# A change to a kernel

A Trainium2 kernel in raw Bass. Each change is traced through the code before it is run; then its result is given, and at the end why.

## The inputs

From the reference program:

~~~python
kernel_name = 'mk_early_fusion_d4_tok_img768_r4_2c52f2'
~~~

The reference program's inputs, by name, type and shape:

~~~text
x: float32 [16, 3, 84, 84]
txt: float32 [16, 77, 192]
L0_tok_conv_w: float32 [192, 3, 16, 16]
L0_tok_conv_b: float32 [192]
L0_tok_pos_table: float32 [1024, 192]
L0_attn_W_qkv: float32 [576, 192]
L0_attn_b_qkv: float32 [576]
L0_ffn_ln1_g: float32 [192]
L0_ffn_ln1_b: float32 [192]
L0_ffn_qkv_w: float32 [192, 576]
L0_ffn_qkv_b: float32 [576]
L0_ffn_proj_w: float32 [192, 192]
L0_ffn_proj_b: float32 [192]
L0_ffn_ln2_g: float32 [192]
L0_ffn_ln2_b: float32 [192]
L0_ffn_gate_w: float32 [192, 8]
L0_ffn_w1: float32 [8, 192, 768]
L0_ffn_b1: float32 [8, 768]
L0_ffn_w2: float32 [8, 768, 192]
L0_ffn_b2: float32 [8, 192]
L1_attn_qkv_w: float32 [576, 192]
L1_attn_qkv_b: float32 [576]
L1_attn_ln_g: float32 [192]
L1_attn_ln_b: float32 [192]
L1_ffn_ln_gamma: float32 [192]
L1_ffn_ln_beta: float32 [192]
L1_ffn_router_w: float32 [192, 8]
L1_ffn_w1: float32 [8, 192, 768]
L1_ffn_w2: float32 [8, 768, 192]
L2_attn_W_q_lin: float32 [192, 192]
L2_attn_b_q_lin: float32 [192]
L2_attn_W_k_lin: float32 [192, 192]
L2_attn_b_k_lin: float32 [192]
L2_attn_W_v_lin: float32 [192, 192]
L2_attn_b_v_lin: float32 [192]
L2_attn_W_q_loc: float32 [192, 192]
L2_attn_b_q_loc: float32 [192]
L2_attn_W_k_loc: float32 [192, 192]
L2_attn_b_k_loc: float32 [192]
L2_attn_W_v_loc: float32 [192, 192]
L2_attn_b_v_loc: float32 [192]
L2_attn_W_out: float32 [192, 192]
L2_attn_b_out: float32 [192]
L2_attn_W_g1: float32 [576, 192]
L2_attn_b_g1: float32 [192]
L2_attn_W_g2: float32 [192, 192]
L2_attn_b_g2: float32 [192]
L2_attn_gamma1: float32 [192]
L2_attn_beta1: float32 [192]
L2_ffn_P: float32 [8, 192, 16]
L2_ffn_C: float32 [8, 64, 16]
L2_ffn_W1: float32 [8, 64, 16, 32]
L2_ffn_b1: float32 [8, 64, 32]
L2_ffn_W2: float32 [8, 64, 32, 16]
L2_ffn_b2: float32 [8, 64, 16]
L2_ffn_G1: float32 [128, 64]
L2_ffn_g1b: float32 [64]
L2_ffn_G2: float32 [64, 192]
L2_ffn_g2b: float32 [192]
L3_attn_w_attn: float32 [192, 576]
L3_attn_w_proj: float32 [192, 192]
L3_attn_b_proj: float32 [192]
L3_ffn_gate_weight: float32 [16, 192]
L3_ffn_Wg: float32 [16, 768, 192]
L3_ffn_Wu: float32 [16, 768, 192]
L3_ffn_Wd: float32 [16, 192, 768]
L3_ffn_Ws_g: float32 [384, 192]
L3_ffn_Ws_u: float32 [384, 192]
L3_ffn_Ws_d: float32 [192, 384]
~~~

## The kernel

This version passes the check below. Parts that the changes do not touch are left out, as marked.

~~~python
import math
from contextlib import ExitStack
import concourse.bass as bass
from concourse import mybir
B = 16
L = 102
NP = 25
D = 192
C = 2
K = D // C
H = 12
HD = D // H
# ... lines 13 to 15 left out
T = B * L
CONV_K = 6
GB = 4
G = B // GB
# ... lines 20 to 22 left out
E01 = 8
F = 768
FM = F // 128
NS = 8
# ... lines 27 to 43 left out
TILES = (2 * T + E01 * 127) // 128
# ... lines 45 to 89 left out
class Steps:
    def __init__(self, eng, sem, before=0):
        self.eng, self.sem, self.before, self.n = eng, sem, before, 0
    def done(self, ins):
        ins.then_inc(self.sem, 1)
        self.n += 1
    def wait(self):
        self.eng.wait_ge(self.sem, self.before + self.n)
SEM_BANK = 72
def fill(pe, g, bank, n):
    halves = g["pack_const"][:, 0:256].bitcast(BF16)
    for _ in range(n):
        pe.matmul(bank, halves[:, 0:128], halves[:, :], start=True, stop=True)
# ... lines 103 to 110 left out
        for sem in self.used:
# ... lines 112 to 114 left out
    def sb(self, name, shape, dt=F32):
        return self.stack.enter_context(self.nc.sbuf_tensor(f"{self.phase}_{name}", shape, dt))
    def sem(self, name):
        handle = self.nc.alloc_semaphore(f"{self.phase}_{name}", self.bank[len(self.used)])
        self.used.append(handle)
        return handle
def embed(nc, g, dram):
    with ExitStack() as stack:
# ... lines 123 to 133 left out
        ps = g["ps"]
        block = stack.enter_context(nc.Block())
        def moves(eng, first):
            eng.wait_ge(emb_ready, G)
            for j in range(first, first + 2):
                eng.dma_start(g["h"][0:NP, j:B:GB, :], emb[j * NP:(j + 1) * NP, :, :]).then_inc(moved, 16)
# ... lines 140 to 180 left out
class Norm:
# ... lines 182 to 185 left out
        self.moments = m.sb(name + "_moments", [L, 2, 2])
        self.shifted = m.sb(name + "_shifted", [L, times, 2])
        self.rstd = m.sb(name + "_rstd", [L, times, 2])
# ... lines 189 to 207 left out
    def pool(self, pool, i):
        pool.wait_ge(self.var_ready, i + 1)
        pool.tensor_tensor(self.rstd[:, :, :], self.shifted[:, :, :], self.neg_half, ALU.pow).then_inc(self.rstd_ready, 1)
def retention(nc, g, dram):
# ... lines 212 to 214 left out
    ps, h = g["ps"], g["h"]
    with ExitStack() as stack:
        m = Memory(nc, g, stack, "ret")
        stats = m.sb("stats", [L, GB, 6])
        moments = m.sb("moments", [L, 2, GB, 2])
        shifted = m.sb("shifted", [L, GB])
        rstd = m.sb("rstd", [L, GB])
# ... lines 222 to 335 left out
        def _(dve):
            steps = Batch(dve, dve_steps)
            def normalise(q):
# ... lines 339 to 344 left out
                dve.tensor_scalar(shifted[:, :], moments[:, q % 2, :, 1], EPS, None, ALU.add).then_inc(var_ready, 1)
                dve.wait_ge(rstd_ready, q + 1)
                for b in range(GB):
                    dve.tensor_scalar(z[:, q % 2, b, :], h[:, GB * q + b, :], moments[:, q % 2, b, 0:1],
                                      rstd[:, b:b + 1], ALU.subtract, ALU.mult).then_inc(z_ready, 1)
# ... lines 350 to 353 left out
            def values_kept(q, a):
                dve.wait_ge(v_ps, 2 * q + a + 1)
                dve.tensor_tensor(v[:, 2 * a:2 * a + 2, :], pair_bank(1, L)[:, 0:2 * D].rearrange("p (b d) -> p b d", b=2),
                                  w.at("bv").unsqueeze(1).broadcast_to([L, 2, D]), ALU.add).then_inc(v_ready, 1)
            def decayed(q):
                dve.wait_ge(s_ps, q + 1)
                dve.tensor_tensor(sT[:, :, :], pair_bank(2, L)[:, 0:NG].rearrange("p (b n) -> p b n", b=GB),
                                  w.at("decay").unsqueeze(1).broadcast_to([L, GB, L]), ALU.mult).then_inc(s_ready, 1)
# ... lines 362 to 373 left out
def softmax_attention(nc, g, phase, residual, mask=None, conv=False, project=True, dram=None, experts=None,
# ... lines 375 to 378 left out
    ps, h, x = g["ps"], g["h"], g.get("x")
    two_norms = residual != "plain"
# ... lines 381 to 385 left out
    with ExitStack() as stack:
# ... lines 387 to 688 left out
        def _(dve):
# ... lines 690 to 767 left out
            def divide(i, j, steps):
# ... lines 769 to 774 left out
                dve.tensor_tensor(into.rearrange("p (r t n) -> p t r n", r=RG, t=HT), heads[:, :, :, 0:HD],
                                  sums.unsqueeze(3).broadcast_to([L, HT, RG, HD]), ALU.mult).then_inc(o_ready, 1)
# ... lines 777 to 840 left out
class Batch:
    def __init__(self, eng, sem):
        self.eng, self.sem, self.n = eng, sem, 0
    def done(self, ins):
        ins.then_inc(self.sem, 1)
        self.n += 1
    def wait(self):
        self.eng.wait_ge(self.sem, self.n)
# ... lines 849 to 860 left out
def fusion_and_gates(nc, g, dram):
    w, wf = g["l2a"], g["l2f"]
    ident = g["const"].at("ident")
    ps, h, xT, o = g["ps"], g["h"], g["xT_all"], g["o_all"]
    with ExitStack() as stack:
# ... lines 866 to 880 left out
        moments = m.sb("moments", [L, B, 2])
        shifted = m.sb("shifted", [L, B])
        rstd = m.sb("rstd", [L, B])
# ... lines 884 to 887 left out
        kept = m.sb("kept", [L, B, NS, 8])
# ... lines 889 to 915 left out
        z_stored = [m.sem(f"z_stored{a}") for a in range(2)]
# ... lines 917 to 927 left out
        def four(q):
            return slice(q * GB, (q + 1) * GB)
# ... lines 930 to 935 left out
        def rows_of(c):
            return slice(64 * (c % 2), 64 * (c % 2 + 1))
        g_stores = (64, 32)
        def split(n):
            return n // GB % 2 == 0
        def split_before(n):
            return sum(split(k) for k in range(n))
# ... lines 943 to 946 left out
        def _(sp):
# ... lines 948 to 950 left out
            for c in range(G):
                there = four(c)
                sp.wait_ge(z2_ready, GB * (c + 1))
                sp.wait_ge(z3_ready, GB * (c + 1))
                for n, (p, q) in enumerate(PAIRS):
                    sp.dma_start(g["z_pairs"][:, n * NR:(n + 1) * NR, there, :].rearrange("s k b l -> s k (b l)"),
                                 z_parts[:, c % 2, q - 1, :, :]).then_inc(z_stored[c % 2], 16)
# ... lines 958 to 969 left out
                if c == 1:
                    for a in range(2):
                        sp.wait_ge(z_stored[a], 16 * len(PAIRS))
# ... lines 973 to 978 left out
            for a in range(2):
                sp.wait_ge(z_stored[a], 16 * len(PAIRS) * (G // 2))
# ... lines 981 to 985 left out
        def _(pool):
            pool.memset(lin_v[:, :, D:D + 1], 1.0).then_inc(ones_ready, 1)
            for t in range(B + 2):
                c, e = t // GB, t - 2
                if t % GB == 0 and c < G:
                    pool.wait_ge(var_ready, c + 1)
                    pool.tensor_tensor(rstd[:, four(c)], shifted[:, four(c)], g["const"].at("neg_half16")[:, 0:GB],
                                       ALU.pow).then_inc(rstd_ready, 1)
                n = t - 1
                if 0 <= n < B:
# ... lines 996 to 998 left out
                    pool.tensor_tensor(expo[:, :, :], score[:, n % 2, :, 0:NM], kept[:, n, :, 0:1].broadcast_to([L, NS, NM]),
                                       ALU.subtract).then_inc(below_ready, 1)
                if t < B:
                    pool.wait_ge(z2_ready, t + 1)
                    pool.tensor_tensor(z_parts[:, c % 2, 2, t % GB, :], z_left[:, :], z_parts[:, c % 2, 1, t % GB, :],
                                       ALU.subtract).then_inc(z3_ready, 1)
                if e >= 0 and split(e):
                    pool.wait_ge(g2_ready, split_before(e + 1))
                    pool.tensor_tensor(g_parts[:, e // GB // 2, 2, :, e % GB, :], g_left[:, :, :],
                                       g_parts[:, e // GB // 2, 1, :, e % GB, :], ALU.subtract).then_inc(g3_ready, 1)
        @block.tensor
        def _(pe):
# ... lines 1011 to 1042 left out
            def mix_transposes(q):
# ... lines 1044 to 1046 left out
                for n in range(2 * C):
                    if n >= 2:
                        if n == 2 and q + 1 < G:
                            pe.wait_ge(lin_x_ready, 4 * (q + 2))
                        fill(pe, g, ps[:, 1, 0, :], 4 if n == 2 else 2)
# ... lines 1052 to 1072 left out
            def fused_transposes(q):
                pe.wait_ge(gate_in, q + 1)
                fill(pe, g, ps[:, 0, 0, :], 10)
# ... lines 1076 to 1099 left out
            def shares(c, half):
# ... lines 1101 to 1107 left out
                for b in range(GB):
                    last = pe.matmul(gT_bank[rows_of(c), b * L:(b + 1) * L],
# ... lines 1110 to 1112 left out
            def step(t):
                biased, shared = (t - 6) // GB if t % GB == 2 else -1, (t - 8) // GB if t % GB == 0 else -1
                if 0 <= t < B:
                    if t % GB == 0:
                        if t // GB + 2 < G:
                            pe.wait_ge(lin_x_ready, 4 * (t // GB + 2) + 2)
                        fill(pe, g, ps[:, 1, 1, :], 10)
# ... lines 1120 to 1144 left out
                if t > B - GB:
                    fill(pe, g, ps[:, 1, 1, :], 4)
# ... lines 1147 to 1187 left out
        def _(act):
# ... lines 1189 to 1219 left out
            def biases(c, half):
                act.wait_ge(b2_ps, 2 * c + half + 1)
                act.activation(bias[rows_of(c), c // 2, half, :, :],
                               gT_bank[rows_of(c)].rearrange("p (b n) -> p b n", b=GB), ACT.Copy).then_inc(b2_ready, 1)
            def shares(c, half):
                act.wait_ge(share_ps, 2 * c + half + 1)
                act.activation(per_sum[rows_of(c), c // 2, half, :, :],
                               gT_bank[rows_of(c)].rearrange("p (b n) -> p b n", b=GB), ACT.Copy)\
                   .then_inc(share_ready, 1)
            def step(t):
# ... lines 1230 to 1243 left out
                if 0 <= t < B:
# ... lines 1245 to 1248 left out
                    if t >= 2 * GB and t % GB == 0:
                        act.wait_ge(z_stored[t // GB % 2], 16 * len(PAIRS) * (t // GB // 2))
# ... lines 1251 to 1262 left out
                if 0 <= n < B:
                    act.wait_ge(gT_ps, n + 1)
                    if split(n):
# ... lines 1266 to 1273 left out
                if 0 <= n < B and split(n):
# ... lines 1275 to 1298 left out
        def _(dve):
# ... lines 1300 to 1305 left out
            def values(q):
# ... lines 1307 to 1309 left out
                for n in range(2):
                    last = dve.tensor_tensor(lin_v[:, 2 * n:2 * n + 2, 0:D], pair_at(1, 1, n),
                                             w.at("lin_bv").unsqueeze(1).broadcast_to([L, 2, D]), ALU.add)
# ... lines 1313 to 1317 left out
            def lin_results(q):
                dve.wait_ge(lin_o_ps, q + 1)
                for n in range(2):
                    last = dve.tensor_scalar(lin_d[:, 2 * n:2 * n + 2].unsqueeze(2), pair_at(1, 1, n, D + 1)[:, :, D:D + 1],
# ... lines 1322 to 1328 left out
                for n in range(2):
                    last = dve.tensor_tensor(lin_o[:, 2 * n:2 * n + 2, :], pair_at(1, 1, n),
                                             lin_d[:, 2 * n:2 * n + 2].unsqueeze(2).broadcast_to([L, 2, D]), ALU.mult)
                last.then_inc(lin_o_ready, 1)
            def differences(q):
# ... lines 1334 to 1336 left out
                steps.done(dve.tensor_tensor(diff[:, :, :], lin_o[:, :, :], o[:, four(q), :], ALU.subtract))
            def based(q):
                steps.done(dve.tensor_tensor(h[:, four(q), :], h[:, four(q), :],
                                             w.at("bo").unsqueeze(1).broadcast_to([L, GB, D]), ALU.add))
            def gates(q):
# ... lines 1342 to 1344 left out
                for n in range(2):
                    last = dve.tensor_tensor(gate[:, 2 * n:2 * n + 2, :], pair_at(0, 0, n),
                                             w.at("bg2").unsqueeze(1).broadcast_to([L, 2, D]), ALU.add)
                last.then_inc(gate_in, 1)
            def fuse(q):
                dve.wait_ge(gate_open, q + 1)
                steps.wait()
                steps.done(dve.tensor_tensor(diff[:, :, :], diff[:, :, :], gate[:, :, :], ALU.mult))
                steps.wait()
                dve.tensor_tensor(gate[:, :, :], diff[:, :, :], o[:, four(q), :], ALU.add).then_inc(fused_ready, 1)
# ... lines 1355 to 1361 left out
            def spread_of(c):
# ... lines 1363 to 1366 left out
                for b in range(c * GB, (c + 1) * GB):
                    steps.done(dve.bn_aggr(moments[:, b, :], stats[:, b, :]))
                steps.wait()
                dve.tensor_scalar(shifted[:, four(c)], moments[:, four(c), 1], EPS, None, ALU.add).then_inc(var_ready, 1)
            def normed(n):
# ... lines 1372 to 1374 left out
                dve.tensor_scalar(z[:, n % GB, :], h[:, n, :], moments[:, n, 0:1], rstd[:, n:n + 1],
                                  ALU.subtract, ALU.mult).then_inc(z_ready, 1)
            def step(t):
# ... lines 1378 to 1380 left out
                if 0 <= n < B:
# ... lines 1382 to 1387 left out
                    dve.tensor_copy(kept[:, n, :, 0:KEEP], best[:, :, 0:KEEP]).then_inc(best_ready, 1)
                if 0 <= t < B:
# ... lines 1390 to 1393 left out
                    dve.tensor_tensor(z_left[:, :], sT_bank, z_parts[:, t // GB % 2, 0, t % GB, :], ALU.subtract)\
                       .then_inc(z1_left, 1)
                if 0 <= n < B:
# ... lines 1397 to 1399 left out
                    for k in range(NS):
                        last = dve.match_replace(marked[:, k, :], kept[:, n, k, :], score[:, n % 2, k, :], MARK)
                    steps.done(last)
                if 0 <= n < B:
# ... lines 1404 to 1407 left out
                    dve.scalar_tensor_tensor(chosen[:, n % 2, :, :], marked[:, :, 0:NM], MARK, expo[:, :, :],
                                             ALU.is_ge, ALU.mult).then_inc(chosen_ready, 1)
                e = t - 2
                if 0 <= e < B and split(e):
# ... lines 1412 to 1415 left out
                    dve.tensor_tensor(g_left[:, :, :], gT_split, g_parts[:, e // GB // 2, 0, :, e % GB, :], ALU.subtract)\
                       .then_inc(g1_left, 1)
                c = (t - 4) // GB
                if t % GB == 0 and 0 <= c < G:
                    mine = kept[:, four(c), :, :].rearrange("p b s k -> p (b s) k")
                    if c:
                        steps.wait()
                    dve.tensor_tensor(few[:, :, :], mine[:, :, 0:KEEP], mine[:, :, 0:1].broadcast_to([L, GB * NS, KEEP]),
                                      ALU.subtract).then_inc(few_ready, 1)
                c = (t - 6) // GB
                if t % GB == 2 and 0 <= c < G:
# ... lines 1427 to 1433 left out
                    for half in range(2):
                        mine = share[:, :].rearrange("p (b s) -> p b s", b=GB)[:, :, half * (NS // 2):(half + 1) * (NS // 2)]
                        last = dve.tensor_copy(wide[:, half, :, :].rearrange("p b (s k) -> p b s k", s=NS // 2),
                                               mine.unsqueeze(3).broadcast_to([L, GB, NS // 2, NR]))
# ... lines 1438 to 1440 left out
            steps.done(dve.memset(kept[:, :, :, KEEP:8], NEVER))
# ... lines 1442 to 1484 left out
def routed_experts(nc, g, dram, phase, pack, func, two_norms, sub_parts=False):
    w, const = g[pack], g["const"]
    ident, iota = const.at("ident"), const.at("iota")
    bias = "b2" in g["down_fields"][phase]
    ps, h, x = g["ps"], g["h"], g["x"]
    xs, ys = g["xs"], g["ys"]
    width = g["down_width"][phase]
    NE = B * E01
    with ExitStack() as stack:
        m = Memory(nc, g, stack, phase)
        neg_half = const.at("neg_half16")
        norms = 1 + two_norms
        stats = m.sb("stats", [L, B, 6])
        moments = m.sb("moments", [L, B, 2])
        shifted = m.sb("shifted", [L, norms, B])
        rstd = m.sb("rstd", [L, norms, B])
        z = g["rows_z"]
        xT = m.sb("xT", [K, C, B * L])
        logits = m.sb("logits", [L, B, E01])
        best = m.sb("best", [L, B, 8])
        place = m.sb("place", [L, B, 8], U32)
        placef = m.sb("placef", [L, B, 2])
        gap = m.sb("gap", [L, B])
# ... lines 1508 to 1513 stand in the diff
        held = m.sb("held", [L, E01])
        enough = m.sb("enough", [L, E01, 13])
        tiles_of = [m.sb(f"tiles_of{n}", [L, 4 + E01]) for n in range(2)]
        rank = m.sb("rank", [L, B, E01])
        where = m.sb("where", [L, B, 2, E01])
        slotf = m.sb("slotf", [L, B, 2])
        slot = g["slot"]
        split = m.sb("split", [L, 2, B * 2], U32)
        splitf = m.sb("splitf", [L, 2, B * 2])
        named = m.sb("named", [L, B * 2, 2, TILES], BF16)
        token_sums = m.sb("token_sums", [128, 2 * TILES])
        tokens = m.sb("tokens", [128, TILES], U32)
        passed = m.sb("passed", [1, TILES, E01])
        ownerf = m.sb("ownerf", [1, TILES])
        owner = m.sb("owner", [1, TILES], mybir.dt.int32)
        up = m.sb("up", [128, 3, F + F // 2])
        down = m.sb("down", [128, E01, width])
        xt = m.sb("xt", [128, 3, 2 * WIDE])
# ... lines 1532 to 1540 stand in the diff
        z_ready, xT_ps, xT_ready = m.sem("z_ready"), m.sem("xT_ps"), m.sem("xT_ready")
        logits_ps, gap_ready, ratio_ready = m.sem("logits_ps"), m.sem("gap_ready"), m.sem("ratio_ready")
        both_ready, count_ps, slot_ready = m.sem("both_ready"), m.sem("count_ps"), m.sem("slot_ready")
# ... lines 1544 to 1551 stand in the diff
        xtT_ps, xtT_ready = m.sem("xtT_ps"), m.sem("xtT_ready")
        hid_ps, hid_ready, y_ps, y_ready = m.sem("hid_ps"), m.sem("hid_ready"), m.sem("y_ps"), m.sem("y_ready")
        stored = [m.sem(f"stored{j}") for j in range(2)]
        if sub_parts:
# ... lines 1556 to 1562 left out
        def expert_of(eng, i):
            return eng.value_load(owner[0:1, i:i + 1], min_val=0, max_val=E01 - 1)
        def four(q):
            return slice(q * GB, (q + 1) * GB)
# ... lines 1567 to 1579 stand in the diff
                if i >= 3:
                    sp.wait_ge(hid_ps, 2 * (i - 2))
                sp.dma_start(up[:, i % 3, :],
                             dram[phase + "_up"][ds(expert_of(sp, i), 1)].rearrange("e p n -> p (e n)"))\
# ... lines 1584 to 1587 left out
            for e in range(E01):
# ... lines 1589 to 1593 left out
            sp.dma_start(rows[:, :, 0:D], z[:, 0:B, :]).then_inc(z_stored, 16)
            sp.dma_start(rows[:, :, D:2 * WIDE], z[:, 0:B, WIDE:D]).then_inc(z_stored, 16)
# ... lines 1596 to 1598 left out
            for i in range(TILES):
                if i + 3 < TILES:
# ... lines 1601 to 1603 left out
            store(TILES - 1)
            if sub_parts:
                sp.wait_ge(part_steps, 20)
            for j in range(2):
                sp.wait_ge(stored[j], 16 * ((TILES + 1 - j) // 2))
        @block.gpsimd
        def _(pool):
            for q in range(G):
                pool.wait_ge(var_ready, q + 1)
                pool.tensor_tensor(rstd[:, :, four(q)], shifted[:, :, four(q)],
# ... lines 1614 to 1619 stand in the diff
                if n == 0:
                    pool.wait_ge(raw_loaded, 16)
                elif n >= 4:
                    pool.wait_ge(part_steps, n - 3)
# ... lines 1624 to 1626 left out
                else:
                    pool.tensor_tensor(raw[:, quarter], raw[:, quarter], part, ALU.subtract).then_inc(part_steps, 1)
            for i in range(TILES):
# ... lines 1630 to 1637 left out
        def _(pe):
# ... lines 1639 to 1663 left out
            def down_products(i, expert):
                pe.wait_ge(hid_ready, 2 * (i + 1))
                if i >= 2:
                    pe.wait_ge(y_ready, i - 1)
                wd = down_at(expert, "w")
                for t in range(FM):
# ... lines 1670 to 1676 stand in the diff
                for b in range(GB):
                    pe.wait_ge(z_ready, q * GB + b + 1)
                    for c in range(C):
                        last = pe.transpose(z_bank(q, c)[:, b * L:(b + 1) * L], z[:, q * GB + b, c * K:(c + 1) * K],
                                            ident[0:L, 0:L])
                last.then_inc(xT_ps, 1)
            def gate_products(q):
                pe.wait_ge(xT_ready, q + 1)
                for b in range(GB):
                    for c in range(C):
                        last = pe.matmul(logits_at(q)[:, b * E01:(b + 1) * E01],
                                         xT[:, c, (q * GB + b) * L:(q * GB + b + 1) * L],
                                         w.at("gate", C)[:, c, :], start=(c == 0), stop=(c == C - 1))
                last.then_inc(logits_ps, 1)
            turn_rows(0)
# ... lines 1692 to 1707 stand in the diff
            pe.wait_ge(tokens_ready, 1)
            fill(pe, g, ps[:, 0, 0, :], 12)
            pe.wait_ge(owner_ready, 1)
            pe.wait_ge(down_loaded, 16 * E01)
            transposes(0)
            for i in range(TILES):
                up_products(i)
                if i + 1 < TILES:
# ... lines 1716 to 1718 left out
            down_products(TILES - 1, expert_of(pe, TILES - 1))
        @block.scalar
        def _(act):
# ... lines 1722 to 1729 left out
            if bias:
                act.wait_ge(owner_ready, 1)
                act.wait_ge(down_loaded, 16 * E01)
            for i in range(TILES):
# ... lines 1734 to 1749 left out
        def _(dve):
            steps = Batch(dve, dve_steps)
            source = h if two_norms else x
            def spread_of(q):
                for b in range(q * GB, (q + 1) * GB):
                    steps.done(dve.bn_stats(stats[:, b, :], source[:, b, :]))
                steps.wait()
                for b in range(q * GB, (q + 1) * GB):
                    steps.done(dve.bn_aggr(moments[:, b, :], stats[:, b, :]))
                steps.wait()
                last = dve.tensor_scalar(shifted[:, 0, four(q)], moments[:, four(q), 1], EPS, None, ALU.add)
                if two_norms:
                    last = dve.tensor_scalar(shifted[:, 1, four(q)], moments[:, four(q), 1], 1.0 + EPS, EPS * EPS,
                                             ALU.mult, ALU.add)
                last.then_inc(var_ready, 1)
            def scaled(q):
                dve.wait_ge(rstd_ready, q + 1)
# ... lines 1767 to 1779 stand in the diff
                steps.wait()
                for b in range(q * GB, (q + 1) * GB):
                    last = dve.max(best[:, b, :], logits[:, b, :])
                steps.done(last)
                steps.wait()
                for b in range(q * GB, (q + 1) * GB):
                    last = dve.max_index(place[:, b, :], best[:, b, :], logits[:, b, :])
                steps.done(last)
            for n in range(2):
                dve.memset(before[n][:, 0:8, :], 0.0)
                steps.done(dve.memset(tiles_of[n][:, 0:4], 0.0))
            spread_of(0)
            for q in range(G):
# ... lines 1793 to 1805 stand in the diff
            steps.wait()
            steps.done(dve.tensor_tensor(picked[:, :, :, :].rearrange("p b k e -> p (b k) e"),
                                         iota[:, 0:E01].unsqueeze(1).broadcast_to([L, 2 * B, E01]),
                                         placef[:, :, :].rearrange("p b k -> p (b k)").unsqueeze(2)
                                         .broadcast_to([L, 2 * B, E01]), ALU.is_equal))
# ... lines 1811 to 1817 left out
            steps.done(dve.tensor_tensor(share[:, 1, 0:B], share[:, 0, 0:B], ratio[:, :], ALU.mult))
# ... lines 1819 to 1825 left out
            steps.done(dve.tensor_scalar(held[:, :], before[0][:, 8 + B - 1, :], 1.0 / 128, None, ALU.mult))
# ... lines 1827 to 1829 left out
            steps.done(dve.tensor_tensor(enough[:, :, :], held[:, :].unsqueeze(2).broadcast_to([L, E01, 13]),
                                         iota[:, 0:13].unsqueeze(1).broadcast_to([L, E01, 13]), ALU.is_gt))
            steps.wait()
            steps.done(dve.tensor_reduce(tiles_of[0][:, 4:4 + E01], enough[:, :, :], AX.X, ALU.add))
            for n, far in enumerate((1, 2, 4)):
                steps.wait()
                steps.done(dve.tensor_tensor(tiles_of[(n + 1) % 2][:, 4:4 + E01], tiles_of[n % 2][:, 4:4 + E01],
                                             tiles_of[n % 2][:, 4 - far:4 + E01 - far], ALU.add))
            steps.wait()
            steps.done(dve.scalar_tensor_tensor(rank[:, :, :],
                                                tiles_of[1][:, 3:3 + E01].unsqueeze(1).broadcast_to([L, B, E01]), 128.0,
                                                rank[:, :, :], ALU.mult, ALU.add))
            steps.wait()
            for k in range(2):
                last = dve.tensor_tensor(where[:, :, k, :], picked[:, :, k, :], rank[:, :, :], ALU.mult)
# ... lines 1845 to 1847 left out
                                         where[:, :, :, :].rearrange("p b k e -> p (b k) e"), AX.X, ALU.add))
            steps.wait()
            dve.tensor_copy(slot[:, :], slotf[:, :, :].rearrange("p b k -> p (b k)")).then_inc(slot_ready, 1)
            dve.wait_ge(slot_ready, 1)
# ... lines 1852 to 1859 stand in the diff
            dve.tensor_tensor(named[:, :, 0, :], at_tile[:, :, :],
# ... lines 1861 to 1870 stand in the diff
            steps.wait()
            steps.done(dve.tensor_reduce(ownerf[:, :], passed[:, :, :], AX.X, ALU.add))
            steps.wait()
            steps.done(dve.tensor_scalar(ownerf[:, :], ownerf[:, :], float(E01 - 1), None, ALU.min))
# ... lines 1875 to 1877 left out
            dve.tensor_copy(token_sums[:, :], ps[:, 1, 2, 0:2 * TILES]).then_inc(sums_kept, 1)
            dve.wait_ge(sums_kept, 1)
            dve.scalar_tensor_tensor(tokens[:, :], token_sums[:, 0:TILES], float(L), token_sums[:, TILES:2 * TILES],
                                     ALU.mult, ALU.add).then_inc(tokens_ready, 1)
            def rows_turned(i):
# ... lines 1883 to 1885 left out
                for c in range(C):
                    last = dve.tensor_scalar(xtT[:, i % 2, c, :], turned(i)[:, c * 128:(c + 1) * 128],
                                             w.at("wide_g")[:, c:c + 1], w.at("wide_b")[:, c:c + 1], ALU.mult, ALU.add)
# ... lines 1889 to 1901 left out
            if bias:
                dve.wait_ge(owner_ready, 1)
                dve.wait_ge(down_loaded, 16 * E01)
            for i in range(TILES):
                if i + 1 < TILES:
# ... lines 1907 to 1913 stand in the diff
def sub_down_load(eng, dram, k, tile, sem):
    first = 4 * (k // 2) + k % 2
    eng.dma_start(tile[:, :, :, :].rearrange("p s t r -> p s (t r)"),
                  dram["sub_down"].rearrange("p (s n) -> p s n", s=NS)[:, first:first + 3:2, :]).then_inc(sem, 16)
def sub_part_loads(eng, g, half, k, z_tile, g_tile, sem):
    first, there = 4 * (k // 2) + k % 2, slice(half * HALF, (half + 1) * HALF)
    eng.dma_start(z_tile[:, :, :, :], g["z_pairs"][first:first + 3:2, :, there, :].rearrange("s k b l -> k s b l"))\
       .then_inc(sem, 16)
    for a in range(3):
        for n in range(2):
            rows = 64 * (k % 2) + 32 * n
            eng.dma_start(g_tile[32 * a:32 * (a + 1), n, :, :],
                          g["g_parts"][a, rows:rows + 32, k // 2, half * HALF:half * HALF + GB, :])\
               .then_inc(sem, 16)
def sub_experts(nc, g, dram):
    w = g["l2f"]
    ps, h = g["ps"], g["h"]
    gates, kept, group, ring, ahead = 3, 4, 4, 8, 8
# ... lines 1932 to 1935 left out
    with ExitStack() as stack:
# ... lines 1937 to 1946 left out
        hidden = m.sb("hidden", [128, kept, 2, NG])
# ... lines 1948 to 1969 left out
        def _(sp):
            def parts(half, k):
                sub_part_loads(sp, g, half, k, zs[half][k], gs[half][k], parts_loaded[half][k])
            def whole_gates(n):
# ... lines 1974 to 1978 left out
                sp.dma_start(whole[:, n % ahead, :, :].rearrange("p c n -> p (c n)"),
                             g["g_whole"][row:row + 4, r, half, :, :].rearrange("e c n -> e (c n)").unsqueeze(0)
                             .broadcast_to([32, 4, 3 * NG]))\
# ... lines 1982 to 1996 left out
        def _(pe):
# ... lines 1998 to 2052 left out
            for p in range(pairs):
# ... lines 2054 to 2057 left out
                elif p >= 3:
                    second(p // 2 - 1)
            second(groups - 1)
            fill(pe, g, ps[:, 0, 2, :], 8)
# ... lines 2062 to 2069 left out
        def _(act):
            for p, (half, r, odd, t, pair) in enumerate(order):
                s = 4 * r + 2 * pair + odd
                act.wait_ge(up_ps, p + 1)
                if p >= kept:
                    act.wait_ge(gated_ready, 2 * ((p - kept) // 2) + 1 + pair)
                    if not pair:
                        act.wait_ge(late_ready, (p - kept) // 2 + 1)
                act.activation(hidden[:, p % kept, :, :], ps[:, 0, 2 * (p % 2):2 * (p % 2) + 2, 0:NG],
# ... lines 2079 to 2086 left out
        def _(pool):
            for q in range(G):
                four = slice(q * GB, (q + 1) * GB)
                pool.tensor_tensor(h[:, four, :], h[:, four, :], w.at("g2b").unsqueeze(1).broadcast_to([L, GB, D]), ALU.add)\
                    .then_inc(based, 1)
            for n in range(groups):
# ... lines 2093 to 2095 left out
                pool.tensor_tensor(gated[:, (4 * n + 1) % ring, :], hidden[:, 2 * n % kept, 1, :], whole[:, n % ahead, 0, :],
                                   ALU.mult).then_inc(late_ready, 1)
        @block.vector
        def _(dve):
            def add_sums(n):
# ... lines 2101 to 2105 left out
                dve.tensor_tensor(part, part, per_sum[:, half, r, :, :], ALU.mult).then_inc(comb_ready, 1)
            for n in range(groups):
                dve.wait_ge(hid_ready, 2 * n + 1)
                dve.wait_ge(gate_ps, n + 1)
                dve.tensor_tensor(gated[:, 4 * n % ring, :], hidden[:, 2 * n % kept, 0, :], gate_bank(n),
                                  ALU.mult).then_inc(gated_ready, 1)
# ... lines 2112 to 2116 left out
                dve.tensor_tensor(gated[:, at:at + 2, :], hidden[:, (2 * n + 1) % kept, :, :], whole[:, n % ahead, 1:3, :],
                                  ALU.mult).then_inc(gated_ready, 1)
# ... lines 2119 to 2125 left out
def chosen_feed_forward(nc, g, dram, out):
    w = g["l3f"]
    ident = g["const"].at("ident")
    ps, h = g["ps"], g["h"]
# ... lines 2130 to 2132 left out
    with ExitStack() as stack:
# ... lines 2134 to 2137 left out
        moments = m.sb("moments", [L, B, 2])
        shifted = m.sb("shifted", [L, B])
        rstd = m.sb("rstd", [L, B])
# ... lines 2141 to 2219 left out
        def _(pe):
# ... lines 2221 to 2236 left out
            fill(pe, g, ps[:, 1, 3, :], 24)
            for q in range(G):
# ... lines 2239 to 2241 left out
                else:
                    fill(pe, g, ps[:, 1, 3, :], 8)
# ... lines 2244 to 2266 left out
            fill(pe, g, ps[:, 0, 3, :], 24)
# ... lines 2268 to 2316 left out
            fill(pe, g, ps[:, 1, 2, :], 24)
# ... lines 2318 to 2362 left out
        def _(pool):
            for q in range(G):
                four = slice(q * GB, (q + 1) * GB)
                pool.wait_ge(var_ready, q + 1)
                pool.tensor_tensor(rstd[:, four], shifted[:, four], g["const"].at("neg_half16")[:, four], ALU.pow)\
                    .then_inc(rstd_ready, 1)
            for q in range(G):
                for t in range(SM):
# ... lines 2371 to 2373 left out
                    pool.tensor_tensor(hidden[:, q % 2, t, :], act_gate[:, q % 2, t, :], act_up[:, q % 2, t, :],
                                       ALU.mult).then_inc(hidden_ready, 1)
# ... lines 2376 to 2401 left out
        def _(dve):
            norms = Batch(dve, norm_steps)
            def group_moments(q):
                four = range(q * GB, (q + 1) * GB)
                for b in four:
                    norms.done(dve.bn_stats(stats[:, b, :], h[:, b, :]))
                norms.wait()
                for b in four:
                    norms.done(dve.bn_aggr(moments[:, b, :], stats[:, b, :]))
                norms.wait()
                dve.tensor_scalar(shifted[:, q * GB:(q + 1) * GB], moments[:, q * GB:(q + 1) * GB, 1], EPS, None, ALU.add)\
                   .then_inc(var_ready, 1)
            def normalised(q):
                dve.wait_ge(rstd_ready, q + 1)
                for b in range(q * GB, (q + 1) * GB):
                    dve.tensor_scalar(x[:, b, :], h[:, b, :], moments[:, b, 0:1], rstd[:, b:b + 1],
                                      ALU.subtract, ALU.mult).then_inc(z_ready, 1)
# ... lines 2419 to 2447 left out
            def keep_larger(far, own, other, into):
# ... lines 2449 to 2462 left out
                steps.done(dve.tensor_tensor(at(ahead), v0, v1, ALU.subtract))
                steps.done(dve.tensor_tensor(at(between), p0, p1, ALU.subtract))
# ... lines 2465 to 2468 left out
                steps.done(dve.scalar_tensor_tensor(at(ahead), at(ahead), 2.0 ** 126, at(between), ALU.mult, ALU.subtract))
                steps.wait()
                steps.done(dve.scalar_tensor_tensor(at(ahead), at(ahead), 0.0, at(between), ALU.is_gt, ALU.mult))
                steps.wait()
                steps.done(dve.tensor_tensor(at0, at(ahead), p1, ALU.add))
                if far is not None:
                    steps.done(dve.tensor_tensor(at1, p0, at(ahead), ALU.subtract))
# ... lines 2476 to 2491 left out
            steps.done(dve.tensor_tensor(apart[:, :, :], front, later[:, :, :], ALU.subtract))
            steps.wait()
            steps.done(dve.tensor_tensor(apart[:, :, :], apart[:, :, :], first[:, :, :], ALU.mult))
# ... lines 2495 to 2497 left out
            def weighted(e):
# ... lines 2499 to 2501 left out
                for a in range(2):
                    last = dve.tensor_scalar(part[:, e % 2, a, :], part_bank(e)[:, a * D:(a + 1) * D],
                                             chosen_score[:, a, e:e + 1], None, ALU.mult)
                last.then_inc(part_ready, 1)
            for e in range(E3):
                for t in range(FM):
# ... lines 2508 to 2511 left out
                    dve.tensor_tensor(expert_hidden[:, e % 2, t, :, :].rearrange("p a n -> p (a n)"),
                                      expert_gate[:, n % 4, :], up_bank(n)[:, 2 * L:4 * L], ALU.mult).then_inc(up_used, 1)
# ... lines 2514 to 2516 left out
def build(nc, dram, out):
    with ExitStack() as stack, ExitStack() as to_layer_1, ExitStack() as to_sub_experts:
        g = {"h": stack.enter_context(nc.sbuf_tensor("h", [L, B + PADS, D], F32)),
             "ps": stack.enter_context(nc.psum_tensor("ps", [128, 2, 4, 512], F32)),
# ... lines 2521 to 2538 left out
        g["ys"] = nc.dram_tensor("slots_out", [TILES * 128, D], F32).ap()
# ... lines 2540 to 2597 left out
    steps = np.arange(L)
# ... lines 2599 to 2702 left out
~~~

## The check

Each version is built for the chip and then run in the instruction-level simulator with its race detector on. The run must end, and the outputs must be finite and agree with the reference within bounds. A version can fail by a data race, a semaphore race, a deadlock, NaN or inf, wrong values, a read of memory that it has not written, or a refusal by the build. The simulator fills memory that was never written with NaN and refuses most reads of bytes that still belong to an earlier tile.

## Change 1, to the kernel above

~~~diff
--- before.py
+++ after.py
@@ -1508,6 +1508,8 @@
         ratio = m.sb("ratio", [L, B])
         total = m.sb("total", [L, B])
         share = g["share"]
+        if two_norms:
+            more, below = m.sb("more", [L, B]), m.sb("below", [L, B])
         picked = m.sb("picked", [L, B, 2, E01])
         both = m.sb("both", [L, B, E01])
         before = [m.sb(f"before{n}", [L, 8 + B, E01]) for n in range(2)]
@@ -1532,9 +1534,9 @@
         xtT = m.sb("xtT", [128, 2, 2, 128])
         hidden = m.sb("hidden", [128, 2, FM, 128])
         y = m.sb("y", [128, 2, D])
-        at_row = x[:, 0:B, :].rearrange("p b d -> p (b d)")[:, 0:B * 128].bitcast(BF16)\
+        at_row = z[:, 0:B, :].rearrange("p b d -> p (b d)")[:, 0:B * 128].bitcast(BF16)\
                                    .rearrange("p (n r) -> p n r", n=2 * B)
-        at_tile = x[:, 0:B, :].rearrange("p b d -> p (b d)")[:, B * 128:B * 128 + B * TILES].bitcast(BF16)\
+        at_tile = z[:, 0:B, :].rearrange("p b d -> p (b d)")[:, B * 128:B * 128 + B * TILES].bitcast(BF16)\
                                     .rearrange("p (n i) -> p n i", n=2 * B)
         dve_steps = m.sem("dve_steps")
         var_ready, rstd_ready = m.sem("var_ready"), m.sem("rstd_ready")
@@ -1544,8 +1546,9 @@
         owner_ready = m.sem("owner_ready")
         x_loaded, earlier = g["x_loaded"], g["earlier_moves"][phase]
         z_stored, at_row_ready, named_ready = m.sem("z_stored"), m.sem("at_row_ready"), m.sem("named_ready")
+        h_kept = m.sem("h_kept")
         tokens_ps, tokens_ready = m.sem("tokens_ps"), m.sem("tokens_ready")
-        sums_kept = m.sem("sums_kept")
+        sums_kept, split_ready, at_row_late = m.sem("sums_kept"), m.sem("split_ready"), m.sem("at_row_late")
         x_before = 16 * (TILES // 3) * earlier
         up_loaded = [m.sem(f"up_loaded{j}") for j in range(3)]
         down_loaded = m.sem("down_loaded")
@@ -1567,13 +1570,16 @@
         def z_bank(q, c):
             return ps[0:K, 0, 2 * (q % 2) + c, 0:NG]
         def logits_at(q):
-            return ps[0:L, 1, q, 0:GB * E01]
+            return ps[0:L, 1, 0, q * GB * E01:(q + 1) * GB * E01]
         def turned(i):
             return ps[:, 1, i % 2, 0:2 * 128]
         def hid_bank(i, half):
             return ps[:, 0, 2 * (i % 2) + half, 0:3 * 128]
         def y_bank(i):
             return ps[:, 1, 2 + i % 2, 0:D]
+        def rows_of(eng, n):
+            return eng.tensor_tensor(at_row[:, n:n + 8, :], iota.unsqueeze(1).broadcast_to([L, 8, 128]),
+                                     splitf[:, 1, n:n + 8].unsqueeze(2).broadcast_to([L, 8, 128]), ALU.is_equal)
         @block.sync
         def _(sp):
             def load_up(i):
@@ -1614,6 +1620,9 @@
                                    neg_half[:, 0:norms * GB].rearrange("p (a n) -> p a n", a=norms), ALU.pow)\
                     .then_inc(rstd_ready, 1)
             pool.wait_ge(z_stored, 32)
+            pool.wait_ge(split_ready, 1)
+            for n in range(B, 2 * B, 8):
+                rows_of(pool, n).then_inc(at_row_late, 1)
             pool.wait_ge(tokens_ready, 1)
             def split_quarter(n):
                 quarter = slice(n % 4 * NM * 8, (n % 4 + 1) * NM * 8)
@@ -1670,7 +1679,7 @@
                     last = pe.matmul(y_bank(i), hidden[:, i % 2, t, :], wd[:, t * D:(t + 1) * D],
                                      start=(t == 0), stop=(t == FM - 1))
                 last.then_inc(y_ps, 1)
-            fill(pe, g, ps[:, 0, 0, :], 28)
+            fill(pe, g, ps[:, 1, 3, :], 20)
             def turn_rows(q):
                 if q >= 2:
                     pe.wait_ge(xT_ready, q - 1)
@@ -1692,16 +1701,21 @@
             for q in range(G):
                 if q + 1 < G:
                     turn_rows(q + 1)
+                    fill(pe, g, ps[:, 1, 3, :], 4)
                 gate_products(q)
+            fill(pe, g, ps[:, 1, 3, :], 12)
             pe.wait_ge(both_ready, 1)
             flat = both[:, :, :].rearrange("p b e -> p (b e)")
             pe.matmul(ps[0:L, 1, 1, 0:NE], const.at("ones"), flat, start=True, stop=True)
             pe.matmul(ps[0:L, 1, 1, NE:2 * NE], const.at("earlier"), flat, start=True, stop=True)\
               .then_inc(count_ps, 1)
+            fill(pe, g, ps[:, 1, 3, :], 16)
             pe.wait_ge(named_ready, 1)
             for n in range(2 * B):
-                if n % 8 == 0:
+                if n % 8 == 0 and n < B:
                     pe.wait_ge(at_row_ready, n // 8 + 1)
+                elif n % 8 == 0:
+                    pe.wait_ge(at_row_late, (n - B) // 8 + 1)
                 last = pe.matmul(ps[:, 1, 2, 0:2 * TILES], at_row[:, n, :],
                                  named[:, n, :, :].rearrange("p a i -> p (a i)"), start=(n == 0), stop=(n == 2 * B - 1))
             last.then_inc(tokens_ps, 1)
@@ -1767,13 +1781,12 @@
                 for b in range(q * GB, (q + 1) * GB):
                     dve.tensor_scalar(z[:, b, :], source[:, b, :], moments[:, b, 0:1], rstd[:, norms - 1, b:b + 1],
                                       ALU.subtract, ALU.mult).then_inc(z_ready, 1)
-                if two_norms:
-                    for b in range(q * GB, (q + 1) * GB):
-                        steps.done(dve.tensor_scalar(x[:, b, :], source[:, b, :], moments[:, b, 0:1], rstd[:, 0, b:b + 1],
-                                                     ALU.subtract, ALU.mult))
-                    steps.wait()
-            def kept(q):
-                steps.done(dve.tensor_tensor(h[:, four(q), :], h[:, four(q), :], x[:, four(q), :], ALU.add))
+            def kept(i):
+                if two_norms and 0 <= i < B:
+                    dve.tensor_scalar(h[:, i, :], h[:, i, :], more[:, i:i + 1], below[:, i:i + 1], ALU.mult, ALU.subtract)\
+                       .then_inc(h_kept, 1)
+                elif not two_norms and 0 <= i < G:
+                    dve.tensor_tensor(h[:, four(i), :], h[:, four(i), :], x[:, four(i), :], ALU.add).then_inc(h_kept, 1)
             def two_best(q):
                 dve.wait_ge(logits_ps, q + 1)
                 steps.done(dve.tensor_copy(logits[:, four(q), :].rearrange("p b e -> p (b e)"), logits_at(q)))
@@ -1793,13 +1806,11 @@
                 if q + 1 < G:
                     spread_of(q + 1)
                 scaled(q)
-                if q:
-                    kept(q - 1)
-            two_best(0)
-            two_best(1)
-            two_best(2)
-            kept(G - 1)
-            two_best(3)
+            if two_norms:
+                steps.done(dve.tensor_scalar(more[:, :], rstd[:, 0, :], 1.0, None, ALU.add))
+                steps.done(dve.tensor_tensor(below[:, :], moments[:, :, 0], rstd[:, 0, :], ALU.mult))
+            for q in range(G):
+                two_best(q)
             dve.tensor_tensor(gap[:, :], best[:, :, 1], best[:, :, 0], ALU.subtract).then_inc(gap_ready, 1)
             steps.wait()
             steps.done(dve.tensor_copy(placef[:, :, :], place[:, :, 0:2]))
@@ -1852,8 +1863,9 @@
             dve.tensor_scalar(split[:, 0, :], slot[:, :], 7, None, ALU.logical_shift_right)
             steps.done(dve.tensor_scalar(split[:, 1, :], slot[:, :], 127, None, ALU.bitwise_and))
             steps.wait()
-            steps.done(dve.tensor_copy(splitf[:, :, :], split[:, :, :]))
-            steps.wait()
+            dve.tensor_copy(splitf[:, :, :], split[:, :, :]).then_inc(split_ready, 1)
+            dve.wait_ge(split_ready, 1)
+            dve.wait_ge(z_stored, 32)
             steps.done(dve.tensor_tensor(at_tile[:, :, :], iota[:, 0:TILES].unsqueeze(1).broadcast_to([L, 2 * B, TILES]),
                                          splitf[:, 0, :].unsqueeze(2).broadcast_to([L, 2 * B, TILES]), ALU.is_equal))
             steps.wait()
@@ -1861,10 +1873,8 @@
                               const.at("sample").unsqueeze(2).broadcast_to([L, 2 * B, TILES]), ALU.mult)
             dve.tensor_scalar(named[:, :, 1, :], at_tile[:, :, :], const.at("token"), None, ALU.mult)\
                .then_inc(named_ready, 1)
-            for n in range(0, 2 * B, 8):
-                dve.tensor_tensor(at_row[:, n:n + 8, :], iota.unsqueeze(1).broadcast_to([L, 8, 128]),
-                                  splitf[:, 1, n:n + 8].unsqueeze(2).broadcast_to([L, 8, 128]), ALU.is_equal)\
-                   .then_inc(at_row_ready, 1)
+            for n in range(0, B, 8):
+                rows_of(dve, n).then_inc(at_row_ready, 1)
             steps.done(dve.tensor_tensor(passed[:, :, :], iota[0:1, 0:TILES].unsqueeze(2).broadcast_to([1, TILES, E01]),
                                          tiles_of[1][0:1, 4:4 + E01].unsqueeze(1).broadcast_to([1, TILES, E01]),
                                          ALU.is_ge))
@@ -1907,7 +1917,9 @@
                     rows_turned(i + 1)
                 if i:
                     result(i - 1)
+                kept(i - 4)
             result(TILES - 1)
+            dve.wait_ge(h_kept, B if two_norms else G)
 def sub_up_load(eng, g, k, tile, sem):
     first = 4 * (k // 2) + k % 2
     eng.dma_start(tile[:, :, :], g["up_pairs"][first:first + 3:2, :, :].rearrange("s k n -> k s n")).then_inc(sem, 16)
~~~

### Trace

1. Hunks in order.
 - `more`, `below` [L, B] are added when `two_norms`.
 - `at_row` and `at_tile` move from `x` to `z`.
 - Semaphores `h_kept`, `split_ready` and `at_row_late` are added.
 - `logits_at(q)` moves from bank (1, q) to bank (1, 0), columns 32q to 32q+31.
 - `rows_of` is added; Pool builds `at_row` rows 16..31.
 - PE fills move to bank (1, 3), with more of them; PE waits on `at_row_late` for n = 16 and 24.
 - DVE drops the `x` normalisation; `kept` moves into the tile loop.
 - `two_best` runs for q = 0..3 after all `scaled` calls.
 - `splitf` signals `split_ready`, DVE waits `z_stored` >= 32, and the block ends with a wait on `h_kept`.

2. `more` and `below`. They read `rstd[:, 0, :]` for all 16 samples. `scaled(3)` begins with `dve.wait_ge(rstd_ready, q + 1)`, value 4, so Pool's four writes have landed. `moments` was waited for inside `spread_of`. Both writes go through `steps.done`, and the `steps.wait()` calls in `two_best` precede the much later reads in `kept`. Algebra: the old result is h + (h - m)r, the new one h(1 + r) - mr, which is equal. Both scalars are [L, 1] F32 operands in SBUF, and the op is legal on VectorE.

3. `kept` counts. TILES = (2*1632 + 8*127)//128 = 4280//128 = 33. The loop gives i - 4 from -4 to 28. With two norms, i - 4 = 0..15 signals 16 times, and the last wait is B = 16. Without, 0..3 signals four times, and the last wait is G = 4. Each call touches a different slice of `h`, and the normalisation reads of `h` ended earlier on the same engine with `z_ready` increments. The `x` read by the non-two-norm form is no longer overwritten by `at_row`. Closed for the printed accesses.

4. Could `at_row` or `at_tile` overrun `z`? `at_row` takes 16*128 = 2048 words, bitcast to 4096 BF16 = 32*128. `at_tile` takes 16*33 = 528 words, or 1056 BF16 = 32*33. The total of 2576 words fits in 16*192 = 3072. The dtype of `rows_z` is allocated in a left-out line.

5. Could the overwrite meet a reader of `z`? The readers are SP's two row DMAs and PE's transposes. The DMAs add 16 each, and both writers wait for `z_stored` >= 32, the full sum, so an intermediate value cannot pass. PE's transposes precede `gate_products(3)`, whose `logits_ps` = 4 is awaited in `two_best(3)`. DVE passes that before signalling `split_ready`, and Pool waits for `split_ready`. Both writers are therefore behind both readers.

6. Pool's share. `for n in range(B, 2 * B, 8)` gives n = 16, 24. PE waits for 1 at n = 16 and 2 at n = 24. DVE gives n = 0, 8 with `at_row_ready` 1 and 2. The regions are disjoint. Pool's operands are `iota`, `splitf` and `at_row`, all SBUF, so its lack of a PSUM port does not matter. `splitf` is complete at `split_ready`. DVE's own wait replaces the removed `steps.wait()`. `split` was written under the still present wait before it.

7. The PE fills that the change moves or adds use `ps[:, 1, 3, :]`. Bank (1, 3) no longer holds logits; its next use is `y_bank` for odd i, written later by PE itself. The fills share no bank with the transposes in (0, 0..3), the logits in (1, 0), the counts in (1, 1) or the token sums in (1, 2). No second engine reads (1, 3) while they run.

8. `logits_at`. Writer: `gate_products(q)`, whose printed waits are only `pe.wait_ge(xT_ready, q + 1)`. Reader: `two_best(q)`, with `dve.wait_ge(logits_ps, q + 1)` and then `dve.tensor_copy(..., logits_at(q))`. Formerly q = 0 was bank (1, 0), q = 1 bank (1, 1), and so on, so a read of q beside a write of q + 1 used separate banks. Now all four are bank (1, 0), columns 0-31, 32-63, 64-95 and 96-127, on the same partitions 0..101.

9. Are the values preserved across `start=(c == 0)`? The flag clears written-bits over the whole bank but not data. Each pair c = 0, 1 finishes before the next b starts, so no open sum loses its bit. The numbers are intact in PSUM.

10. Does anything keep DVE out of the bank while PE writes it? First trip: DVE issues `scaled(0..3)`, the last increment taking `z_ready` to 16, then the two small operations (when `two_norms`), then `two_best(0)`, which needs only `logits_ps` >= 1. That value can be there long before. PE at that moment still has `turn_rows(3)`, four fills, `gate_products(2)` and `gate_products(3)` ahead. `gate_products(3)` cannot even start before the end of `scaled(3)`, because its transposes need `z_ready` = 16. So DVE's copies of q = 0, 1 and 2 have no edge to the eight matmuls of q = 3.

11. Middle trip: `two_best(2)` starts its copy at `logits_ps` = 3. PE's next work is `gate_products(3)`, held only by `xT_ready` = 4, which comes from the evacuation of the transposes. No printed PE wait refers to a DVE read of logits. Last trip: `two_best(3)` waits for 4, when PE has finished, and is safe. The reads for q = 0..2 can overlap writes to the bank.

12. Is a disjoint column range enough? The Trainium skill's PSUM page says that two engines in one bank and 32-partition quadrant collide even at disjoint columns, that the hardware does not arbitrate, and that reads then return wrong data. Partitions 0..101 share all four quadrants. The protection by separate banks was removed and no wait replaced it.

13. Remaining places. Three semaphores join the phase bank against `SEM_BANK = 72`; the total is in left-out lines. `more` and `below` cost 128 bytes per partition, small. Later users of bank (1, 0), `turned(0)`, come after `tokens_ready`, far behind the last logits copy.

14. Weighing. The counts, the alias onto `z` and the Pool share hold in the printed lines. The logits sharing one bank leave DVE reads unordered with PE writes in that bank, a PSUM bank conflict. The remaining doubt is whether the detector treats disjoint columns of one bank as a conflict; if it looks only at bytes, the values are right and the run would end well. The forecast is a bank conflict between `gate_products` and the copy in `two_best`.

Verdict before the run: it fails with a data race (chance of passing: 35 in 100).

### Result

The version was refused by the build.

~~~text
AssertionError: tensor_tensor on nc.gpsimd: is_equal with in0 dt.float32, in1 dt.float32 and out dt.bfloat16 has no Pool-engine datapath: with a floating-point out the Pool engine runs only pow, or add, subtract and mult on floating-point inputs (neuron-cc: NCC_IBIR766 "the Pool engine only supports pow/add/subtract/mult for float TensorTensor", or NCC_IXCG966 / NCC_IXCG083 when in0 is a 32- or 64-bit integer); use nc.vector.tensor_tensor
  line 2570, in <lambda>: routed_experts(nc, g, dram, "l0", "l0r", ACT.Gelu, False)),
  line 1615, in routed_experts: @block.gpsimd
  line 1625, in _: rows_of(pool, n).then_inc(at_row_late, 1)
  line 1581, in rows_of: return eng.tensor_tensor(at_row[:, n:n + 8, :], iota.unsqueeze(1).broadcast_to([L, 8, 128]),
~~~

## Trying a fix

The build refuses `tensor_tensor` on `nc.gpsimd`: `is_equal` with two float32 inputs and a bfloat16 output has no Pool datapath. Line 1625, `rows_of(pool, n).then_inc(at_row_late, 1)`, passes Pool into the new helper, whose line 1581 compares `iota` with `splitf` into the BF16 view `at_row`. Step 6 checked where the operands lie, but not the operation with its dtypes. A repair can use an engine that has the comparison, with both `at_row_late` increments kept for PE's waits. DVE already builds rows 0..15 with it, so it builds rows 16..31 too; only the Pool share goes. No other printed Pool call compares. Apart from the message, steps 10 to 12 name a hazard in bank (1, 0): waiting for all `G` logits increments orders each DVE copy after PE's last logits write there.

~~~diff
--- before.py
+++ after.py
@@ -1621,7 +1621,4 @@
                     .then_inc(rstd_ready, 1)
             pool.wait_ge(z_stored, 32)
-            pool.wait_ge(split_ready, 1)
-            for n in range(B, 2 * B, 8):
-                rows_of(pool, n).then_inc(at_row_late, 1)
             pool.wait_ge(tokens_ready, 1)
             def split_quarter(n):
@@ -1789,5 +1786,5 @@
                     dve.tensor_tensor(h[:, four(i), :], h[:, four(i), :], x[:, four(i), :], ALU.add).then_inc(h_kept, 1)
             def two_best(q):
-                dve.wait_ge(logits_ps, q + 1)
+                dve.wait_ge(logits_ps, G)
                 steps.done(dve.tensor_copy(logits[:, four(q), :].rearrange("p b e -> p (b e)"), logits_at(q)))
                 steps.wait()
@@ -1876,4 +1873,6 @@
             for n in range(0, B, 8):
                 rows_of(dve, n).then_inc(at_row_ready, 1)
+            for n in range(B, 2 * B, 8):
+                rows_of(dve, n).then_inc(at_row_late, 1)
             steps.done(dve.tensor_tensor(passed[:, :, :], iota[0:1, 0:TILES].unsqueeze(2).broadcast_to([1, TILES, E01]),
                                          tiles_of[1][0:1, 4:4 + E01].unsqueeze(1).broadcast_to([1, TILES, E01]),
~~~

No comparison stays on Pool, and DVE raises `at_row_late` to 1 and 2, as PE expects. DVE's `split_ready` and `z_stored` waits cover the late rows. The wait for `G` logits follows all `scaled` calls, and no printed PE wait depends on `two_best`, so a deadlock is unlikely. Left over are the semaphore total, SBUF space and the aliasing of `rows_z`, which rest on left-out lines and were hidden by the early refusal. Chance of passing: 80 in 100.

The patched version passed the check.

The run confirms that building all 32 rows of `at_row` on DVE cures the fault for the check; the patched version was not run on a chip. It gives up Pool's half. The wait for `G` also gives up the overlap of the first `two_best` calls with later gate products. No run was made with the Pool share moved and that wait left out, so its need for the check is not proven. `at_row_late` could now be folded into `at_row_ready`. The sentence that no printed PE wait depends on `two_best` was too wide: DVE raises `named_ready` only after `two_best`, and PE waits for it. That wait follows every `gate_products` call, so it closes no cycle with the wait for `G`.

## Why change 1 failed

The deciding rule comes from the builder's message: with a floating-point output, a Pool `tensor_tensor` runs only pow, or add, subtract and mult on floating-point inputs. A comparison is none of these. Before the change, the loop over n = 0, 8, 16 and 24 issued this one as `dve.tensor_tensor`, and that choice of engine kept it legal. The builder stops at the first such call, so no instruction had been simulated.

On a chip. The build refuses this version, so no program exists and nothing reaches a chip.

The trace in hindsight. Step 6 went wrong: "Pool's operands are `iota`, `splitf` and `at_row`, all SBUF, so its lack of a PSUM port does not matter." It tested memory but not the operation with its dtypes. Every Pool `tensor_tensor` printed in the earlier kernel uses `pow`, `subtract`, `mult` or `add`, so this was the first comparison printed for that engine and needed its own check. Step 14 repeats the error where it counts the Pool share among the things that hold, and the verdict of a data race names the wrong kind of failure.

Steps 8 to 12 describe a second suspicion: no printed wait orders DVE's logits copies with PE's later logits writes into bank (1, 0). The build stopped before it could be tested, and the patched version adds the wait, so no run shows whether the race detector objects. Even with that fault real, a build refusal comes before any race. The counts in steps 3, 4 and 13 hold when redone.

To carry over. When a change moves a `tensor_tensor` from the Vector engine to Pool, check the ALU operation together with input and output dtypes, as well as the memory. By the builder's message, a comparison such as `is_equal` with a floating-point output is refused there.
